# Reworked start-up staging of tables and weights, and rescheduled late fills, unholds, splits and dense layers across the engines in the DLRM tower kernel

A Trainium2 kernel in raw Bass, reviewed for correctness before it was run.

## The reference

~~~python
import numpy as np
import jax
import jax.numpy as jnp
def _softmax(x, axis=-1):
    return jax.nn.softmax(x, axis=axis)
def _gelu(x):
    return jax.nn.gelu(x, approximate=True)
def _silu(x):
    return jax.nn.silu(x)
def _sigmoid(x):
    return jax.nn.sigmoid(x)
def _layernorm(x, axis=-1, eps=1e-05):
    m = jnp.mean(x, axis=axis, keepdims=True)
    v = jnp.var(x, axis=axis, keepdims=True)
    return (x - m) / jnp.sqrt(v + eps)
def _scatter_add(tgt, idx, src, axis=0):
    return tgt.at[idx].add(src)
def _segment_sum(src, seg, n):
    return jax.ops.segment_sum(src, seg, n)
kernel_name = 'mk_dlrm_tower_d1_rec_r8_702ea5'
def setup_inputs(seed: int=0):
    np.random.seed(seed)
    _w = jnp.asarray
    def _rec_inputs():
        import jax
        import jax.numpy as jnp
        _tk = jax.random.key(seed)
        ids = jnp.stack([jax.random.randint(jax.random.fold_in(_tk, 200 + f), (2048,), 0, v, jnp.int32) for f, v in enumerate([1250, 12500, 1250, 125000, 1250, 1250, 1000, 1000, 12500, 1000, 1000, 1000, 1000, 1250, 12500, 1000, 1000, 12500, 12500, 1000, 12500, 1250, 1000, 1250, 1250, 12500])], axis=1)
        tbl_0 = 0.05 * jax.random.normal(jax.random.fold_in(_tk, 500 + 0), (1250, 128), jnp.float32)
        tbl_1 = 0.05 * jax.random.normal(jax.random.fold_in(_tk, 500 + 1), (12500, 128), jnp.float32)
        tbl_2 = 0.05 * jax.random.normal(jax.random.fold_in(_tk, 500 + 2), (1250, 128), jnp.float32)
        tbl_3 = 0.05 * jax.random.normal(jax.random.fold_in(_tk, 500 + 3), (125000, 128), jnp.float32)
        tbl_4 = 0.05 * jax.random.normal(jax.random.fold_in(_tk, 500 + 4), (1250, 128), jnp.float32)
        tbl_5 = 0.05 * jax.random.normal(jax.random.fold_in(_tk, 500 + 5), (1250, 128), jnp.float32)
        tbl_6 = 0.05 * jax.random.normal(jax.random.fold_in(_tk, 500 + 6), (1000, 128), jnp.float32)
        tbl_7 = 0.05 * jax.random.normal(jax.random.fold_in(_tk, 500 + 7), (1000, 128), jnp.float32)
        tbl_8 = 0.05 * jax.random.normal(jax.random.fold_in(_tk, 500 + 8), (12500, 128), jnp.float32)
        tbl_9 = 0.05 * jax.random.normal(jax.random.fold_in(_tk, 500 + 9), (1000, 128), jnp.float32)
        tbl_10 = 0.05 * jax.random.normal(jax.random.fold_in(_tk, 500 + 10), (1000, 128), jnp.float32)
        tbl_11 = 0.05 * jax.random.normal(jax.random.fold_in(_tk, 500 + 11), (1000, 128), jnp.float32)
        tbl_12 = 0.05 * jax.random.normal(jax.random.fold_in(_tk, 500 + 12), (1000, 128), jnp.float32)
        tbl_13 = 0.05 * jax.random.normal(jax.random.fold_in(_tk, 500 + 13), (1250, 128), jnp.float32)
        tbl_14 = 0.05 * jax.random.normal(jax.random.fold_in(_tk, 500 + 14), (12500, 128), jnp.float32)
        tbl_15 = 0.05 * jax.random.normal(jax.random.fold_in(_tk, 500 + 15), (1000, 128), jnp.float32)
        tbl_16 = 0.05 * jax.random.normal(jax.random.fold_in(_tk, 500 + 16), (1000, 128), jnp.float32)
        tbl_17 = 0.05 * jax.random.normal(jax.random.fold_in(_tk, 500 + 17), (12500, 128), jnp.float32)
        tbl_18 = 0.05 * jax.random.normal(jax.random.fold_in(_tk, 500 + 18), (12500, 128), jnp.float32)
        tbl_19 = 0.05 * jax.random.normal(jax.random.fold_in(_tk, 500 + 19), (1000, 128), jnp.float32)
        tbl_20 = 0.05 * jax.random.normal(jax.random.fold_in(_tk, 500 + 20), (12500, 128), jnp.float32)
        tbl_21 = 0.05 * jax.random.normal(jax.random.fold_in(_tk, 500 + 21), (1250, 128), jnp.float32)
        tbl_22 = 0.05 * jax.random.normal(jax.random.fold_in(_tk, 500 + 22), (1000, 128), jnp.float32)
        tbl_23 = 0.05 * jax.random.normal(jax.random.fold_in(_tk, 500 + 23), (1250, 128), jnp.float32)
        tbl_24 = 0.05 * jax.random.normal(jax.random.fold_in(_tk, 500 + 24), (1250, 128), jnp.float32)
        tbl_25 = 0.05 * jax.random.normal(jax.random.fold_in(_tk, 500 + 25), (12500, 128), jnp.float32)
        _rk = jax.random.fold_in(_tk, 7)
        r_dense_x = -0.000514642 + 1.00011 * jax.random.normal(jax.random.fold_in(_rk, 101), (2048, 128), jnp.float32)
        W_top1 = 0.0456912 * jax.random.normal(jax.random.fold_in(_tk, 801), (479, 512), jnp.float32)
        W_top2 = 0.0441942 * jax.random.normal(jax.random.fold_in(_tk, 802), (512, 256), jnp.float32)
        W_top3 = 0.0625 * jax.random.normal(jax.random.fold_in(_tk, 803), (256, 1), jnp.float32)
        b_top1 = jnp.zeros((512,), jnp.float32)
        b_top2 = jnp.zeros((256,), jnp.float32)
        return (r_dense_x, ids, tbl_0, tbl_1, tbl_2, tbl_3, tbl_4, tbl_5, tbl_6, tbl_7, tbl_8, tbl_9, tbl_10, tbl_11, tbl_12, tbl_13, tbl_14, tbl_15, tbl_16, tbl_17, tbl_18, tbl_19, tbl_20, tbl_21, tbl_22, tbl_23, tbl_24, tbl_25, W_top1, b_top1, W_top2, b_top2, W_top3)
    r_dense_x, ids, tbl_0, tbl_1, tbl_2, tbl_3, tbl_4, tbl_5, tbl_6, tbl_7, tbl_8, tbl_9, tbl_10, tbl_11, tbl_12, tbl_13, tbl_14, tbl_15, tbl_16, tbl_17, tbl_18, tbl_19, tbl_20, tbl_21, tbl_22, tbl_23, tbl_24, tbl_25, W_top1, b_top1, W_top2, b_top2, W_top3 = _rec_inputs()
    def _L0_rec_setup():
        import jax, jax.numpy as jnp
        import numpy as np
        F = 26
        D = 128
        B = 2048
        _TRIU_I, _TRIU_J = np.triu_indices(F + 1, k=1)
        _TRIU_I = jnp.asarray(_TRIU_I)
        _TRIU_J = jnp.asarray(_TRIU_J)
        key = jax.random.key(seed)
        k1, k2 = jax.random.split(key)
        sparse_x = jax.random.normal(k1, (B, F, D), dtype=jnp.float32)
        dense_x = jax.random.normal(k2, (B, D), dtype=jnp.float32)
        return {'sparse_x': sparse_x, 'dense_x': dense_x}
    _L0_rec_all = _L0_rec_setup()
    _L0_rec_in = {k: v for k, v in _L0_rec_all.items() if k in ()}
    del _L0_rec_all
    return {'r_dense_x': r_dense_x, 'ids': ids, 'tbl_0': tbl_0, 'tbl_1': tbl_1, 'tbl_2': tbl_2, 'tbl_3': tbl_3, 'tbl_4': tbl_4, 'tbl_5': tbl_5, 'tbl_6': tbl_6, 'tbl_7': tbl_7, 'tbl_8': tbl_8, 'tbl_9': tbl_9, 'tbl_10': tbl_10, 'tbl_11': tbl_11, 'tbl_12': tbl_12, 'tbl_13': tbl_13, 'tbl_14': tbl_14, 'tbl_15': tbl_15, 'tbl_16': tbl_16, 'tbl_17': tbl_17, 'tbl_18': tbl_18, 'tbl_19': tbl_19, 'tbl_20': tbl_20, 'tbl_21': tbl_21, 'tbl_22': tbl_22, 'tbl_23': tbl_23, 'tbl_24': tbl_24, 'tbl_25': tbl_25, 'W_top1': W_top1, 'b_top1': b_top1, 'W_top2': W_top2, 'b_top2': b_top2, 'W_top3': W_top3}
def reference(r_dense_x, ids, tbl_0, tbl_1, tbl_2, tbl_3, tbl_4, tbl_5, tbl_6, tbl_7, tbl_8, tbl_9, tbl_10, tbl_11, tbl_12, tbl_13, tbl_14, tbl_15, tbl_16, tbl_17, tbl_18, tbl_19, tbl_20, tbl_21, tbl_22, tbl_23, tbl_24, tbl_25, W_top1, b_top1, W_top2, b_top2, W_top3):
    import jax
    import jax.numpy as jnp
    def _L0_rec_ref(sparse_x, dense_x):
        import jax, jax.numpy as jnp
        import numpy as np
        F = 26
        D = 128
        B = 2048
        _TRIU_I, _TRIU_J = np.triu_indices(F + 1, k=1)
        _TRIU_I = jnp.asarray(_TRIU_I)
        _TRIU_J = jnp.asarray(_TRIU_J)
        combined = jnp.concatenate([sparse_x, dense_x[:, None, :]], axis=1)
        interact = jnp.einsum('bfd,bgd->bfg', combined, combined)
        return interact[:, _TRIU_I, _TRIU_J]
    e = jnp.stack([tbl_0[ids[:, 0]], tbl_1[ids[:, 1]], tbl_2[ids[:, 2]], tbl_3[ids[:, 3]], tbl_4[ids[:, 4]], tbl_5[ids[:, 5]], tbl_6[ids[:, 6]], tbl_7[ids[:, 7]], tbl_8[ids[:, 8]], tbl_9[ids[:, 9]], tbl_10[ids[:, 10]], tbl_11[ids[:, 11]], tbl_12[ids[:, 12]], tbl_13[ids[:, 13]], tbl_14[ids[:, 14]], tbl_15[ids[:, 15]], tbl_16[ids[:, 16]], tbl_17[ids[:, 17]], tbl_18[ids[:, 18]], tbl_19[ids[:, 19]], tbl_20[ids[:, 20]], tbl_21[ids[:, 21]], tbl_22[ids[:, 22]], tbl_23[ids[:, 23]], tbl_24[ids[:, 24]], tbl_25[ids[:, 25]]], axis=1)
    z = _L0_rec_ref(e, r_dense_x)
    z = z.reshape(z.shape[0], -1)
    h = jnp.concatenate([z, r_dense_x], axis=1)
    h = jnp.maximum(h @ W_top1 + b_top1, 0.0)
    h = jnp.maximum(h @ W_top2 + b_top2, 0.0)
    y = h @ W_top3
    return y
_drawn_inputs = setup_inputs
def setup_inputs(seed=0):
    import zlib
    import numpy as np
    out = dict(_drawn_inputs(seed))
    spreads = {'b_top1': (0.0, 0.1), 'b_top2': (0.0, 0.1)}
    factors = {}
    for name, (base, spread) in spreads.items():
        noise = np.random.default_rng([zlib.crc32(name.encode()), seed]).standard_normal(out[name].shape)
        drawn = base * np.exp(spread * noise) if base else spread * noise
        out[name] = jnp.asarray(drawn.astype(out[name].dtype))
    for name, factor in factors.items():
        out[name] = (out[name] * factor).astype(out[name].dtype)
    return out
~~~

## The kernel before

This version passed the check below.

~~~python
from contextlib import ExitStack
import concourse.bass as bass
from concourse import mybir
F32 = mybir.dt.float32
F32R = mybir.dt.float32r
I32 = mybir.dt.int32
ALU = mybir.AluOpType
ACT = mybir.ActivationFunctionType
B, D, F = 2048, 128, 26
NF = F + 1
H1, H2 = 512, 256
P = 128
SLOT = 32
TILE = P
PAIR = 2 * TILE
STEPS = B // PAIR
S4 = P // SLOT
GROUPS = TILE // S4
JB = 7
JS = S4 * JB
GW = 256
SETG = 4
SETS = GROUPS // SETG
N1, N2 = H1 // P, H2 // P
OH_FIELDS = (6, 7, 9, 10, 11, 12)
OH_ROWS = 1000
KT = 8
OH_P = OH_ROWS // KT
KH = KT // 2
NOH = len(OH_FIELDS)
ITEMS = [list(range(i, min(NOH, i + 2))) for i in range(0, NOH, 2)]
NI = len(ITEMS)
FILLS = [(i, k, 4 // len(tb)) for i, tb in enumerate(ITEMS) for k in range(0, KT, 4 // len(tb))]
NFILL = len(FILLS)
BUFS = 3
EARLY = NI - 1
EARLY_T = ITEMS[EARLY - 1][-1] + 1
AHEAD = 9
GATHERED = tuple(f for f in range(F) if f not in OH_FIELDS)
NG = len(GATHERED)
XS = NG
OS = NG + 1
SLOT_OF = GATHERED + (F,) + OH_FIELDS
QF = 4
QUAD_SLOTS = [range(XS, XS + 1)] + [range(v, v + QF) for v in range(0, NG, QF)]
QUADS = len(QUAD_SLOTS)
assert NG % QF == 0 and QUADS % 2 == 0 and NFILL % BUFS == 0 and NFILL == 12 and AHEAD == SETS + 1
LATE = [("quad", 0), ("quad", 1), ("fill", 9), ("quad", 2), ("fill", 10), ("quad", 3), ("fill", 11), ("quad", 4),
        ("quad", 5)]
ALL_FILLS = [("fill", h) for h in range(AHEAD)]
L1_PARTS = SETS - 1
def tower_kernel(nc, x, ids, ids_oh, gathered, oh_tables, w1_pairs, w1_dense, w2, w3, b1, b2, out):
    ctx = ExitStack()
    with ctx:
        sb = lambda name, shape, dt=F32: ctx.enter_context(nc.sbuf_tensor(name, shape, dt))
        ps = lambda name, shape: ctx.enter_context(nc.psum_tensor(name, shape, F32))
        sem = lambda name: ctx.enter_context(nc.semaphore(name))
        ident = sb("ident", [P, P])
        first_row_i = sb("first_row_i", [P, 1], I32)
        first_row = sb("first_row", [P, 1])
        tab = sb("tab", [P, NOH, 2, KT, D], F32R)
        w1_sb = sb("w1_sb", [P, 2, JB + 1, H1], F32R)
        w2_sb = sb("w2_sb", [P, 2, N1, H2], F32R)
        w3_sb = sb("w3_sb", [P, N2])
        b1_sb = sb("b1_sb", [P, N1])
        b2_sb = sb("b2_sb", [P, N2])
        idx = [sb(f"idx{u}", [P, F], I32) for u in range(2)]
        rows = [sb(f"rows{u}", [P, NG + 1, D]) for u in range(2)]
        ids_b = sb("ids_b", [P, NOH, PAIR])
        onehot = [sb(f"onehot{r}", [P, 4 * PAIR], F32R) for r in range(BUFS)]
        emb = sb("emb", [P, GROUPS, 2, S4, SLOT], F32R)
        held = [sb("held0", [P, EARLY_T, TILE]),
                sb("held1", [P, NOH, TILE])]
        x_held = sb("x_held", [P, 2, S4, GROUPS], F32R)
        xz = sb("xz", [P, 2, 2, S4, GROUPS], F32R)
        gram = [sb(f"gram{u}", [P, JS, GROUPS]) for u in range(2)]
        zh = sb("zh", [P, 2, S4, JB, GROUPS], F32R)
        zl = sb("zl", [P, 2, S4, JB, GROUPS], F32R)
        h1 = sb("h1", [P, N1, PAIR])
        h1h = sb("h1h", [P, N1, PAIR], F32R)
        h1l = sb("h1l", [P, N1, PAIR], F32R)
        stage = sb("stage", [P, 512])
        h2 = h1[:, 0:N2, :]
        y_sb = sb("y_sb", [P, 2 * STEPS])
        y_rows = sb("y_rows", [2 * STEPS, TILE])
        turn = [nc.dram_tensor(f"turn{u}", (S4, SLOT, S4, JB * GROUPS), F32).ap() for u in range(2)]
        ps_t = [ps(f"ps_t{i}", [P, QF, TILE]) for i in range(2)]
        ps_g = [ps(f"ps_g{i}", [P, SETG, GW]) for i in range(2)]
        ps_m = [ps(f"ps_m{i}", [P, 2, PAIR]) for i in range(2)]
        consts_made = sem("consts_made")
        small_in = sem("small_in")
        chunk_in = [sem(f"chunk_in{r}") for r in range(5)]
        chunk_h = sem("chunk_h")
        chunk_l = sem("chunk_l")
        pads_zeroed = sem("pads_zeroed")
        room_seen = sem("room_seen")
        idx_in = [sem(f"idx_in{u}") for u in range(2)]
        ids_in = sem("ids_in")
        ids_less = sem("ids_less")
        x_in = [sem(f"x_in{u}") for u in range(2)]
        rows_in = [[sem(f"rows_in{u}_{k}") for k in range(QUADS)] for u in range(2)]
        onehot_made = sem("onehot_made")
        onehot_used = sem("onehot_used")
        item_out = sem("item_out")
        item_l = sem("item_l")
        held_h = sem("held_h")
        held_l = sem("held_l")
        quad_transposed = sem("quad_transposed")
        quad_h = sem("quad_h")
        quad_l = sem("quad_l")
        x_kept = sem("x_kept")
        set_done = sem("set_done")
        set_h = sem("set_h")
        set_moved = sem("set_moved")
        gram_out = [sem(f"gram_out{u}") for u in range(2)]
        z_in = [sem(f"z_in{u}") for u in range(2)]
        z_h = sem("z_h")
        z_l = sem("z_l")
        w1_done = sem("w1_done")
        h1_h = sem("h1_h")
        h1_l = sem("h1_l")
        w2_done = sem("w2_done")
        h2_made = sem("h2_made")
        w3_done = sem("w3_done")
        y_made = sem("y_made")
        y_turned = sem("y_turned")
        y_out = sem("y_out")
        block = ctx.enter_context(nc.Block())
        f32 = lambda ap: ap.bitcast(F32)
        x_t = x.rearrange("(t p) d -> t p d", p=TILE)
        ids_t = ids.rearrange("(t p) f -> t p f", p=TILE)
        ROWS_IN = 16 * QF
        fills_to = [max(h for h, f in enumerate(FILLS) if f[0] == i) + 1 for i in range(NI)]
        ends_item = {n - 1: i for i, n in enumerate(fills_to)}
        chunks = []
        for n in range(NOH):
            rows_of = oh_tables[n].rearrange("(p k) d -> p k d", k=KT)
            for a in range(2):
                ks = slice(KH * a, KH * (a + 1))
                chunks.append((rows_of[:, ks, :], OH_P, tab[0:OH_P, n, 0, ks, :], tab[0:OH_P, n, 1, ks, :]))
        TAB_CHUNKS = len(chunks)
        for jj in range(JB + 1):
            src = w1_pairs[:, jj, :] if jj < JB else w1_dense
            chunks.append((src, P, w1_sb[:, 0, jj, :], w1_sb[:, 1, jj, :]))
        for a in range(2):
            cs = slice(a * N1 // 2, (a + 1) * N1 // 2)
            chunks.append((w2[:, cs, :], P, w2_sb[:, 0, cs, :], w2_sb[:, 1, cs, :]))
        STAGES = [t[:].rearrange("p a b -> p (a b)")[:, 0:512] for t in (gram[0], gram[1])]
        STAGES += [h1[:, 2 * x:2 * x + 2, :].rearrange("p a b -> p (a b)") for x in range(2)] + [stage[:]]
        NS = len(STAGES)
        def staged(c):
            _, parts, hi, _ = chunks[c]
            at = STAGES[c % NS][0:parts, :]
            return at if len(hi.shape) == 2 else at.rearrange("p (a b) -> p a b", a=hi.shape[1])
        def weights_beside(h):
            n = len(chunks) - TAB_CHUNKS
            return range(TAB_CHUNKS + n * h // NFILL, TAB_CHUNKS + n * (h + 1) // NFILL)
        def by_vector(part, a, b):
            return emb[:, :, part, :, a:b].rearrange("p g s f -> p f g s")
        def grouped(ap):
            return ap.rearrange("p f (g s) -> p f g s", s=S4)
        def columns(h):
            _, _, kb = FILLS[h]
            return onehot[h % BUFS][0:OH_P, :].rearrange("p (k n b) -> p k n b", k=kb, b=PAIR)
        @block.gpsimd
        def _(pool):
            nc.gpsimd.memset(ident[:], 0.0).then_inc(consts_made, 1)
            pool.wait_ge(consts_made, 1)
            nc.gpsimd.affine_select(out=ident[:], in_=ident[:], compare_op=ALU.not_equal, fill=1.0, base=0,
                                    pattern=[[-1, P]], channel_multiplier=1).then_inc(consts_made, 1)
            nc.gpsimd.iota(first_row_i[:], pattern=[[1, 1]], base=0, channel_multiplier=-KT).then_inc(consts_made, 1)
            def gather(t, first):
                for u in range(2):
                    pool.wait_ge(idx_in[u], 16 * t + 16)
                    for k in range(1, QUADS):
                        if not first:
                            pool.wait_ge(quad_transposed, 2 * QUADS * t - 2 * QUADS + QUADS * u + k + 1)
                            pool.sem_inc(room_seen, 1)
                        for v in QUAD_SLOTS[k]:
                            f = GATHERED[v]
                            pool.indirect_dma_start(
                                out=rows[u][:, v, :], out_offset=None, in_=gathered[v],
                                in_offset=bass.IndirectOffsetOnAxis(ap=idx[u][:, f:f + 1], axis=0),
                            ).then_inc(rows_in[u][k], 16)
            gather(0, True)
            with pool.Fori(1, STEPS) as t:
                gather(t, False)
        @block.sync
        def _(sp):
            def load_idx(t, u, first):
                if not first:
                    sp.wait_ge(rows_in[u][QUADS - 1], ROWS_IN * t)
                sp.dma_start(idx[u][:], ids_t[2 * t + u]).then_inc(idx_in[u], 16)
            def load_x(t, u, first):
                if not first:
                    sp.wait_ge(quad_transposed, 2 * QUADS * t - 2 * QUADS + QUADS * u + 1)
                sp.dma_start(rows[u][:, XS, :], x_t[2 * t + u]).then_inc(x_in[u], 16)
            def load_ids(t, first):
                if not first:
                    sp.wait_ge(onehot_made, NFILL * t)
                sp.dma_start(ids_b[:].bitcast(I32), ids_oh[:, bass.ts(t, PAIR)].partition_broadcast(P)
                             ).then_inc(ids_in, 16)
            def spread(t, u):
                sp.wait_ge(set_moved, 2 * SETS * t + SETS * (u + 1))
                for s in range(S4):
                    sp.dma_start(turn[u][:, :, s, :].rearrange("q i c -> i q c"),
                                 gram[u][SLOT * s:SLOT * (s + 1), :, :].rearrange("i (q j) g -> i q (j g)", q=S4)
                                 ).then_inc(gram_out[u], 16)
            def gather_z(t, u, first):
                if not first and u == 0:
                    sp.wait_ge(w1_done, 2 * t)
                sp.wait_ge(gram_out[u], 16 * S4 * t + 16 * S4)
                sp.dma_start(f32(zl[:, u]).rearrange("p s j g -> p (s j g)"),
                             turn[u].rearrange("q i s c -> (q i) (s c)")).then_inc(z_in[u], 16)
            def step(t, first, last):
                if not last:
                    load_idx(t + 1, 0, False)
                if not first:
                    spread(t - 1, 1)
                    gather_z(t - 1, 1, False)
                if not last:
                    load_x(t + 1, 0, False)
                    load_ids(t + 1, False)
                    load_idx(t + 1, 1, False)
                spread(t, 0)
                gather_z(t, 0, first)
                if not last:
                    load_x(t + 1, 1, False)
            load_idx(0, 0, True)
            load_ids(0, True)
            load_idx(0, 1, True)
            for u in range(2):
                load_x(0, u, True)
            for c, (src, _, _, _) in enumerate(chunks):
                if c >= NS:
                    sp.wait_ge(chunk_l, c - NS + 1)
                sp.dma_start(staged(c), src).then_inc(chunk_in[c % NS], 16)
            step(0, True, False)
            with sp.Fori(1, STEPS - 1) as t:
                step(t, False, False)
            step(STEPS - 1, False, True)
            spread(STEPS - 1, 1)
            gather_z(STEPS - 1, 1, False)
            sp.wait_ge(y_made, STEPS + 1)
            sp.dma_start(out.rearrange("(t p) o -> t (p o)", p=TILE), y_rows[:]).then_inc(y_out, 16)
            sp.wait_ge(y_out, 16)
        @block.scalar
        def _(act):
            def chunk(c):
                act.wait_ge(chunk_in[c % NS], 16 * (c // NS + 1))
                nc.scalar.copy(chunks[c][2], staged(c)).then_inc(chunk_h, 1)
            def less(t):
                act.wait_ge(ids_in, 16 * t + 16)
                nc.scalar.activation(ids_b[:], ids_b[:].bitcast(I32), ACT.Identity,
                                     bias=first_row[:, 0:1]).then_inc(ids_less, 1)
            def item(t, i):
                act.wait_ge(onehot_used, NFILL * t + fills_to[i])
                a, n = ITEMS[i][0], len(ITEMS[i])
                nc.scalar.copy(held[1][:, a:a + n, :], ps_m[i % 2][:, 0:n, TILE:PAIR])
                src = ps_m[i % 2][:, 0:n, 0:TILE]
                if i < EARLY:
                    nc.scalar.copy(held[0][:, a:a + n, :], src).then_inc(item_out, 1)
                else:
                    nc.scalar.copy(by_vector(0, OS + a, OS + a + n), grouped(src)).then_inc(item_out, 1)
            def unhold(t, u):
                act.wait_ge(item_out, NI * t + (NI if u else EARLY))
                n = held[u].shape[1]
                nc.scalar.copy(by_vector(0, OS, OS + n), grouped(held[u][:])).then_inc(held_h, 1)
            def quad(t, u, k):
                m = QUADS * u + k
                act.wait_ge(quad_transposed, 2 * QUADS * t + m + 1)
                a, n = QUAD_SLOTS[k][0], len(QUAD_SLOTS[k])
                nc.scalar.copy(by_vector(0, a, a + n), grouped(ps_t[m % 2][:, 0:n])).then_inc(quad_h, 1)
            def move_set(t, u, c, first):
                act.wait_ge(set_done, 2 * SETS * t + SETS * u + c + 1)
                if c == 0 and not first:
                    act.wait_ge(gram_out[u], 16 * S4 * t)
                for s in range(S4):
                    ss = slice(SLOT * s, SLOT * (s + 1))
                    last = nc.scalar.activation(
                        gram[u][ss, 0:NF, SETG * c:SETG * (c + 1)].rearrange("p j g -> p g j"),
                        ps_g[c % 2][ss, :, JS * s:JS * s + NF], ACT.Copy, scale=0.5)
                last.then_inc(set_h, 1)
            def split_z(t, u):
                act.wait_ge(z_in[u], 16 * t + 16)
                nc.scalar.copy(zh[:, u], f32(zl[:, u])).then_inc(z_h, 1)
            def layer1(t, bank):
                act.wait_ge(w1_done, 2 * t + bank + 1)
                for i in range(2):
                    n = 2 * bank + i
                    for to in (h1, h1h):
                        last = nc.scalar.activation(to[:, n, :], ps_m[bank][:, i, :], ACT.Relu, bias=b1_sb[:, n:n + 1])
                    last.then_inc(h1_h, 1)
            def layer2(t):
                act.wait_ge(w2_done, t + 1)
                for n in range(N2):
                    last = nc.scalar.activation(h2[:, n, :], ps_m[0][:, n, :], ACT.Relu, bias=b2_sb[:, n:n + 1])
                last.then_inc(h2_made, 1)
            def step(t, first, last):
                if not first:
                    act.wait_ge(set_done, 2 * SETS * t)
                    act.wait_ge(x_kept, 2 * t)
                    act.wait_ge(held_l, 2 * t)
                    unhold(t, 0)
                for what, k in (ALL_FILLS if first else []) + LATE:
                    if what == "quad":
                        quad(t, 0, k)
                    elif k in ends_item:
                        item(t, ends_item[k])
                        if first and ends_item[k] == EARLY - 1:
                            unhold(t, 0)
                    if first and what == "fill":
                        for c in weights_beside(k):
                            chunk(c)
                if first:
                    act.wait_ge(chunk_l, len(chunks))
                if not first:
                    split_z(t - 1, 1)
                for c in range(SETS):
                    move_set(t, 0, c, first)
                    if c == 2 and not last:
                        less(t + 1)
                    if c == 4 and not first:
                        layer1(t - 1, 0)
                act.wait_ge(x_kept, 2 * t + 1)
                for k in range(QUADS):
                    quad(t, 1, k)
                    if k == 1:
                        unhold(t, 1)
                        if not first:
                            layer1(t - 1, 1)
                if not first:
                    layer2(t - 1)
                for c in range(SETS):
                    move_set(t, 1, c, first)
                    if not last and c == fills_to[0] + 1:
                        act.wait_ge(held_l, 2 * t + 2)
                        item(t + 1, 0)
                if not last:
                    item(t + 1, EARLY - 1)
                split_z(t, 0)
            for dst, src in ((b1_sb, b1), (b2_sb, b2), (w3_sb, w3)):
                act.dma_start(dst[:], src).then_inc(small_in, 16)
            act.wait_ge(consts_made, 4)
            less(0)
            for c in range(TAB_CHUNKS):
                chunk(c)
            act.wait_ge(small_in, 48)
            step(0, True, False)
            with act.Fori(1, STEPS - 1) as t:
                step(t, False, False)
            step(STEPS - 1, False, True)
            split_z(STEPS - 1, 1)
            layer1(STEPS - 1, 0)
            layer1(STEPS - 1, 1)
            layer2(STEPS - 1)
        @block.vector
        def _(dve):
            def chunk(c):
                dve.wait_ge(chunk_h, c + 1)
                _, _, hi, lo = chunks[c]
                nc.vector.tensor_tensor(lo, staged(c), f32(hi), ALU.subtract).then_inc(chunk_l, 1)
            def fill(t, h, first):
                i, k0, kb = FILLS[h]
                if h == 0:
                    dve.wait_ge(ids_less, t + 1)
                if h >= BUFS or not first:
                    dve.wait_ge(onehot_used, NFILL * t + h - BUFS + 1)
                for k in range(kb):
                    a, n = ITEMS[i][0], len(ITEMS[i])
                    last = nc.vector.tensor_scalar(columns(h)[:, k], ids_b[0:OH_P, a:a + n, :], float(k0 + k), None,
                                                   ALU.is_equal)
                last.then_inc(onehot_made, 1)
            def item(t, i):
                dve.wait_ge(item_out, NI * t + i + 1)
                a, n = OS + ITEMS[i][0], OS + ITEMS[i][-1] + 1
                nc.vector.tensor_tensor(by_vector(1, a, n), grouped(ps_m[i % 2][:, 0:n - a, 0:TILE]),
                                        f32(by_vector(0, a, n)), ALU.subtract).then_inc(item_l, 1)
            def unhold(t, u):
                dve.wait_ge(held_h, 2 * t + u + 1)
                n = held[u].shape[1]
                nc.vector.tensor_tensor(by_vector(1, OS, OS + n), grouped(held[u][:]), f32(by_vector(0, OS, OS + n)),
                                        ALU.subtract).then_inc(held_l, 1)
            def quad(t, u, k):
                m = QUADS * u + k
                a, n = QUAD_SLOTS[k][0], QUAD_SLOTS[k][-1] + 1
                dve.wait_ge(quad_h, 2 * QUADS * t + m + 1)
                nc.vector.tensor_tensor(by_vector(1, a, n), grouped(ps_t[m % 2][:, 0:n - a]), f32(by_vector(0, a, n)),
                                        ALU.subtract).then_inc(quad_l, 1)
            def keep_x(t, u):
                dve.wait_ge(quad_l, 2 * QUADS * t + QUADS * u + 1)
                to = xz[:, :, 1] if u else x_held[:]
                nc.vector.tensor_copy(to.rearrange("p h s g -> p g h s"), f32(emb[:, :, :, :, XS])).then_inc(x_kept, 1)
            def unhold_x(t, first):
                if not first:
                    dve.wait_ge(w1_done, 2 * t)
                dve.wait_ge(x_kept, 2 * t + 1)
                nc.vector.tensor_copy(xz[:, :, 0], f32(x_held[:]))
            def move_set(t, u, c):
                dve.wait_ge(set_h, 2 * SETS * t + SETS * u + c + 1)
                for s in range(S4):
                    ss = slice(SLOT * s, SLOT * (s + 1))
                    to = gram[u][ss, 0:NF, SETG * c:SETG * (c + 1)].rearrange("p j g -> p g j")
                    last = nc.vector.tensor_tensor(to, ps_g[c % 2][ss, :, JS * (S4 + s):JS * (S4 + s) + NF], to, ALU.add)
                last.then_inc(set_moved, 1)
            def split_z(t, u):
                dve.wait_ge(z_h, 2 * t + u + 1)
                nc.vector.tensor_tensor(zl[:, u], f32(zl[:, u]), f32(zh[:, u]), ALU.subtract).then_inc(z_l, 1)
            def layer1(t, bank):
                for n in range(2 * bank, 2 * bank + 2):
                    dve.wait_ge(h1_h, N1 * t + n + 1)
                    nc.vector.tensor_tensor(h1l[:, n, :], h1[:, n, :], f32(h1h[:, n, :]), ALU.subtract).then_inc(h1_l, 1)
            def keep_y(t):
                dve.wait_ge(w3_done, t + 1)
                nc.vector.tensor_copy(y_sb[:, bass.ts(t, 2)], ps_m[1][:, 0, 0:2]).then_inc(y_made, 1)
            def step(t, first, last):
                if first:
                    for h in range(BUFS):
                        fill(t, h, True)
                else:
                    unhold(t, 0)
                    fill(t, NFILL - 1, False)
                for what, k in (ALL_FILLS if first else []) + LATE:
                    if what == "quad":
                        quad(t, 0, k)
                        continue
                    if k + BUFS < NFILL:
                        fill(t, k + BUFS, first)
                    if k in ends_item and k >= AHEAD:
                        item(t, ends_item[k])
                    if first and k == fills_to[EARLY - 1] - 1:
                        unhold(t, 0)
                    if first:
                        for c in weights_beside(k):
                            chunk(c)
                keep_x(t, 0)
                if first:
                    for u in range(2):
                        nc.vector.memset(gram[u][:, NF:JS, :], 0.0)
                if not first:
                    split_z(t - 1, 1)
                for c in range(SETS):
                    move_set(t, 0, c)
                    if c == 4 and not first:
                        layer1(t - 1, 0)
                    if c in (3, 4, 5) and not last:
                        fill(t + 1, c - 3, False)
                for k in range(QUADS):
                    quad(t, 1, k)
                    if k == 1:
                        unhold(t, 1)
                        if not first:
                            layer1(t - 1, 1)
                unhold_x(t, first)
                keep_x(t, 1)
                for c in range(SETS):
                    move_set(t, 1, c)
                    if not last and c > 0:
                        fill(t + 1, c + BUFS - 1, False)
                    if c == 3 and not first:
                        keep_y(t - 1)
                if not last:
                    fill(t + 1, SETS + BUFS - 1, False)
                split_z(t, 0)
            nc.vector.memset(f32(emb[:, :, :, :, NF:SLOT].rearrange("p g h s f -> p (g h s) f")), 0.0
                             ).then_inc(pads_zeroed, 1)
            dve.wait_ge(consts_made, 3)
            nc.vector.tensor_copy(first_row[:], first_row_i[:]).then_inc(consts_made, 1)
            for c in range(TAB_CHUNKS):
                chunk(c)
            step(0, True, False)
            with dve.Fori(1, STEPS - 1) as t:
                step(t, False, False)
            step(STEPS - 1, False, True)
            split_z(STEPS - 1, 1)
            layer1(STEPS - 1, 0)
            layer1(STEPS - 1, 1)
            keep_y(STEPS - 1)
            dve.wait_ge(y_turned, 1)
            nc.vector.tensor_copy(y_rows[:].rearrange("t (g s) -> t s g", s=S4),
                                  ps_t[0][0:2 * STEPS, 0, :].rearrange("t (s g) -> t s g", s=S4)).then_inc(y_made, 1)
        @block.tensor
        def _(pe):
            def fill(t, h, first):
                i, k0, kb = FILLS[h]
                if h == 0 and not first:
                    pe.wait_ge(h2_made, t - 1)
                if i == 1 and h == fills_to[0] and not first:
                    pe.wait_ge(y_made, t - 1)
                if i >= 2 and h == fills_to[i - 1]:
                    pe.wait_ge(item_out, NI * t + i - 1)
                pe.wait_ge(onehot_made, NFILL * t + h + 1)
                for k in range(kb):
                    for n, tb in enumerate(ITEMS[i]):
                        for part in range(2):
                            last = nc.tensor.matmul(ps_m[i % 2][:, n, :], tab[0:OH_P, tb, part, k0 + k, :],
                                                    columns(h)[:, k, n, :], start=(k0, k, n, part) == (0, 0, 0, 0),
                                                    stop=(k0 + k, n, part) == (KT - 1, len(ITEMS[i]) - 1, 1),
                                                    skip_group_check=True)
                last.then_inc(onehot_used, 1)
            def quad(t, u, k, first):
                m = QUADS * u + k
                if m >= 2 or not first:
                    pe.wait_ge(quad_l, 2 * QUADS * t + m - 1)
                if k == 0:
                    pe.wait_ge(x_in[u], 16 * t + 16)
                else:
                    pe.wait_ge(rows_in[u][k], ROWS_IN * t + ROWS_IN)
                for i, v in enumerate(QUAD_SLOTS[k]):
                    last = nc.tensor.transpose(ps_t[m % 2][:, i, :], rows[u][:, v, :], ident[:])
                last.then_inc(quad_transposed, 1)
            def products(t, u, c, first):
                if c == 0:
                    pe.wait_ge(quad_l, 2 * QUADS * t + QUADS * (u + 1))
                    pe.wait_ge(held_l, 2 * t + u + 1)
                    if u == 0:
                        pe.wait_ge(item_l, (NI - EARLY) * t + NI - EARLY)
                if c >= 2 or u == 1 or not first:
                    pe.wait_ge(set_moved, 2 * SETS * t + SETS * u + c - 1)
                for i in range(SETG):
                    g = SETG * c + i
                    last = nc.tensor.matmul(ps_g[c % 2][:, i, 0:2 * S4 * JS],
                                            emb[:, g, 0].rearrange("p s f -> p (s f)"),
                                            emb[:, g, :, :, 0:JS].rearrange("p h s f -> p (h s) f"),
                                            start=True, stop=True)
                last.then_inc(set_done, 1)
            def terms(w, blocks, n):
                cols = slice(P * n, P * (n + 1))
                return [(w[:, wp, b, cols], v[vp]) for wp, vp in ((0, 0), (0, 1), (1, 0)) for b, v in enumerate(blocks)]
            z_blocks = [[v[:, :, :, jj, :].rearrange("p u s g -> p (u s) g") for v in (zh, zl)] for jj in range(JB)]
            z_blocks.append([xz[:, h].rearrange("p u s g -> p (u s g)") for h in range(2)])
            L1 = [(n, i, *lr) for n in range(N1) for i, lr in enumerate(terms(w1_sb, z_blocks, n))]
            per_block = len(L1) // N1
            def layer1(t, part, parts):
                if part == 0:
                    pe.wait_ge(z_l, 2 * t + 2)
                    pe.wait_ge(x_kept, 2 * t + 2)
                for n, i, lhs, rhs in L1[part * len(L1) // parts:(part + 1) * len(L1) // parts]:
                    last = nc.tensor.matmul(ps_m[n // 2][:, n % 2, :], lhs, rhs, start=i == 0, stop=i == per_block - 1)
                    if n % 2 and i == per_block - 1:
                        last.then_inc(w1_done, 1)
            def layer2(t, n):
                if n == 0:
                    pe.wait_ge(h1_l, N1 * t + N1)
                tt = terms(w2_sb, [(h1h[:, c, :], h1l[:, c, :]) for c in range(N1)], n)
                for i, (lhs, rhs) in enumerate(tt):
                    last = nc.tensor.matmul(ps_m[0][:, n, :], lhs, rhs, start=i == 0, stop=i == len(tt) - 1)
                if n == N2 - 1:
                    last.then_inc(w2_done, 1)
            def layer3(t):
                pe.wait_ge(h2_made, t + 1)
                for u in range(2):
                    for n in range(N2):
                        last = nc.tensor.matmul(ps_m[1][:, 0, u:u + 1], h2[:, n, TILE * u:TILE * (u + 1)],
                                                w3_sb[:, n:n + 1], start=n == 0, stop=n == N2 - 1)
                last.then_inc(w3_done, 1)
            def step(t, first, last):
                for what, k in (ALL_FILLS if first else []) + LATE:
                    if what == "quad":
                        quad(t, 0, k, first)
                    elif what == "fill":
                        if first and FILLS[k][1] == 0:
                            pe.wait_ge(chunk_l, 2 * ITEMS[FILLS[k][0]][-1] + 2)
                        fill(t, k, True)
                for c in range(SETS):
                    if 2 <= c and not first:
                        layer1(t - 1, c - 2, L1_PARTS)
                    products(t, 0, c, first)
                for k in range(QUADS):
                    quad(t, 1, k, first)
                    if k == 1 and not first:
                        layer1(t - 1, L1_PARTS - 1, L1_PARTS)
                    if k in (3, 5) and not first:
                        layer2(t - 1, k // 5)
                for c in range(SETS):
                    products(t, 1, c, first)
                    if not last and c > 0:
                        fill(t + 1, c - 1, first)
                    if c == 3 and not first:
                        layer3(t - 1)
                if not last:
                    fill(t + 1, SETS - 1, first)
                    fill(t + 1, SETS, first)
            pe.wait_ge(consts_made, 3)
            pe.wait_ge(pads_zeroed, 1)
            pe.wait_ge(small_in, 48)
            step(0, True, False)
            pe.wait_ge(chunk_l, len(chunks))
            with pe.Fori(1, STEPS - 1) as t:
                step(t, False, False)
            step(STEPS - 1, False, True)
            layer1(STEPS - 1, 0, 1)
            for n in range(N2):
                layer2(STEPS - 1, n)
            layer3(STEPS - 1)
            pe.wait_ge(y_made, STEPS)
            nc.tensor.transpose(ps_t[0][0:2 * STEPS, 0, :], y_sb[:], ident[:]).then_inc(y_turned, 1)
def kernel(**inputs):
    import numpy as np
    import concourse.bacc as bacc
    from concourse.bass_utils import run_bass_kernel_spmd
    arrays = {name: np.ascontiguousarray(a) for name, a in inputs.items()}
    arrays["ids_oh"] = np.ascontiguousarray(arrays["ids"][:, list(OH_FIELDS)].T)
    w1 = arrays.pop("W_top1")
    pairs = NF * (NF - 1) // 2
    row = np.zeros((NF, NF), np.int64)
    a, b = np.triu_indices(NF, k=1)
    row[a, b] = row[b, a] = np.arange(pairs)
    i, j = np.nonzero(~np.eye(NF, dtype=bool))
    vec = np.array(SLOT_OF)
    laid = np.zeros((S4, SLOT, JB, H1), w1.dtype)
    laid[j // JB, i, j % JB] = w1[row[vec[i], vec[j]]]
    arrays["w1_pairs"] = laid.reshape(P, JB, H1)
    arrays["w1_dense"] = np.ascontiguousarray(w1[pairs:])
    arrays["w2"] = np.ascontiguousarray(arrays.pop("W_top2").reshape(N1, P, H2).transpose(1, 0, 2))
    arrays["w3"] = np.ascontiguousarray(arrays.pop("W_top3").reshape(N2, P).T)
    arrays["b1"] = np.ascontiguousarray(arrays.pop("b_top1").reshape(N1, P).T)
    arrays["b2"] = np.ascontiguousarray(arrays.pop("b_top2").reshape(N2, P).T)
    nc = bacc.Bacc("TRN2", target_bir_lowering=False, num_devices=1)
    ap = {name: nc.dram_tensor(name, a.shape, mybir.dt.from_np(a.dtype), kind="ExternalInput").ap()
          for name, a in arrays.items()}
    out = nc.dram_tensor("y", (B, 1), F32, kind="ExternalOutput").ap()
    tower_kernel(nc, ap["r_dense_x"], ap["ids"], ap["ids_oh"], [ap[f"tbl_{f}"] for f in GATHERED],
                 [ap[f"tbl_{f}"] for f in OH_FIELDS], ap["w1_pairs"], ap["w1_dense"],
                 ap["w2"], ap["w3"], ap["b1"], ap["b2"], out)
    return run_bass_kernel_spmd(nc, [arrays], core_ids=[0]).results[0]["y"]
~~~

## The change

The start-up now stages the one-hot table chunks through ten buffers, borrowing `h1`, `stage`, `gram` and the still empty `rows[1]`, so more loads are in flight early. The conversion of W_top1 and W_top2 moves out of the first fills and into the first half's product sets. In the steady loop `unhold(t, 0)`, the last two one-hot fills, `layer1` bank 1, `layer2` and `split_z(t, 0)` move to places where their inputs should already be ready, so the engines wait less on each other.

~~~diff
--- before.py
+++ after.py
@@ -44,9 +44,9 @@
 QF = 4
 QUAD_SLOTS = [range(XS, XS + 1)] + [range(v, v + QF) for v in range(0, NG, QF)]
 QUADS = len(QUAD_SLOTS)
 assert NG % QF == 0 and QUADS % 2 == 0 and NFILL % BUFS == 0 and NFILL == 12 and AHEAD == SETS + 1
-LATE = [("quad", 0), ("quad", 1), ("fill", 9), ("quad", 2), ("fill", 10), ("quad", 3), ("fill", 11), ("quad", 4),
+LATE = [("quad", 0), ("quad", 1), ("fill", 9), ("fill", 10), ("quad", 2), ("quad", 3), ("fill", 11), ("quad", 4),
         ("quad", 5)]
 ALL_FILLS = [("fill", h) for h in range(AHEAD)]
 L1_PARTS = SETS - 1
 def tower_kernel(nc, x, ids, ids_oh, gathered, oh_tables, w1_pairs, w1_dense, w2, w3, b1, b2, out):
@@ -88,9 +88,9 @@
         ps_g = [ps(f"ps_g{i}", [P, SETG, GW]) for i in range(2)]
         ps_m = [ps(f"ps_m{i}", [P, 2, PAIR]) for i in range(2)]
         consts_made = sem("consts_made")
         small_in = sem("small_in")
-        chunk_in = [sem(f"chunk_in{r}") for r in range(5)]
+        chunk_in = [sem(f"chunk_in{r}") for r in range(10)]
         chunk_h = sem("chunk_h")
         chunk_l = sem("chunk_l")
         pads_zeroed = sem("pads_zeroed")
         room_seen = sem("room_seen")
@@ -144,18 +144,27 @@
             chunks.append((src, P, w1_sb[:, 0, jj, :], w1_sb[:, 1, jj, :]))
         for a in range(2):
             cs = slice(a * N1 // 2, (a + 1) * N1 // 2)
             chunks.append((w2[:, cs, :], P, w2_sb[:, 0, cs, :], w2_sb[:, 1, cs, :]))
-        STAGES = [t[:].rearrange("p a b -> p (a b)")[:, 0:512] for t in (gram[0], gram[1])]
-        STAGES += [h1[:, 2 * x:2 * x + 2, :].rearrange("p a b -> p (a b)") for x in range(2)] + [stage[:]]
+        STAGES = [h1[:, 2 * x:2 * x + 2, :].rearrange("p a b -> p (a b)") for x in range(2)] + [stage[:]]
+        NW = len(STAGES)
+        STAGES += [g[:].rearrange("p j g -> p (j g)")[:, 0:512] for g in gram]
+        STAGES += [rows[1][:, 4 * x:4 * x + 4, :].rearrange("p v d -> p (v d)") for x in range(NG // 4)]
         NS = len(STAGES)
+        def stage_of(c):
+            return c % NS if c < TAB_CHUNKS else (c - TAB_CHUNKS) % NW
+        def chunks_in(c):
+            before = [b for b in range(c) if stage_of(b) == stage_of(c)]
+            return len(before) + 1, before[-1] + 1 if before else 0
         def staged(c):
             _, parts, hi, _ = chunks[c]
-            at = STAGES[c % NS][0:parts, :]
+            at = STAGES[stage_of(c)][0:parts, :]
             return at if len(hi.shape) == 2 else at.rearrange("p (a b) -> p a b", a=hi.shape[1])
-        def weights_beside(h):
+        def tables_beside(h):
+            return range(2 * len(ITEMS[0]) * (h + 2) // 2, min(TAB_CHUNKS, 2 * len(ITEMS[0]) * (h + 3) // 2))
+        def weights_beside(c):
             n = len(chunks) - TAB_CHUNKS
-            return range(TAB_CHUNKS + n * h // NFILL, TAB_CHUNKS + n * (h + 1) // NFILL)
+            return range(TAB_CHUNKS + n * c // SETS, TAB_CHUNKS + n * (c + 1) // SETS)
         def by_vector(part, a, b):
             return emb[:, :, part, :, a:b].rearrange("p g s f -> p f g s")
         def grouped(ap):
             return ap.rearrange("p f (g s) -> p f g s", s=S4)
@@ -171,8 +180,11 @@
             nc.gpsimd.iota(first_row_i[:], pattern=[[1, 1]], base=0, channel_multiplier=-KT).then_inc(consts_made, 1)
             def gather(t, first):
                 for u in range(2):
                     pool.wait_ge(idx_in[u], 16 * t + 16)
+                    if first and u == 1:
+                        pool.wait_ge(chunk_l, TAB_CHUNKS)
+                        pool.sem_inc(room_seen, 1)
                     for k in range(1, QUADS):
                         if not first:
                             pool.wait_ge(quad_transposed, 2 * QUADS * t - 2 * QUADS + QUADS * u + k + 1)
                             pool.sem_inc(room_seen, 1)
@@ -221,21 +233,29 @@
                 if not last:
                     load_x(t + 1, 0, False)
                     load_ids(t + 1, False)
                     load_idx(t + 1, 1, False)
+                if first:
+                    for c in range(TAB_CHUNKS, len(chunks)):
+                        load_chunk(c)
                 spread(t, 0)
                 gather_z(t, 0, first)
                 if not last:
                     load_x(t + 1, 1, False)
+            def load_chunk(c):
+                n, before = chunks_in(c)
+                if before:
+                    sp.wait_ge(chunk_l, before)
+                sp.dma_start(staged(c), chunks[c][0]).then_inc(chunk_in[stage_of(c)], 16)
             load_idx(0, 0, True)
+            load_chunk(0)
             load_ids(0, True)
-            load_idx(0, 1, True)
-            for u in range(2):
-                load_x(0, u, True)
-            for c, (src, _, _, _) in enumerate(chunks):
-                if c >= NS:
-                    sp.wait_ge(chunk_l, c - NS + 1)
-                sp.dma_start(staged(c), src).then_inc(chunk_in[c % NS], 16)
+            for c in range(1, TAB_CHUNKS):
+                load_chunk(c)
+                if c == 4:
+                    load_idx(0, 1, True)
+                    load_x(0, 0, True)
+            load_x(0, 1, True)
             step(0, True, False)
             with sp.Fori(1, STEPS - 1) as t:
                 step(t, False, False)
             step(STEPS - 1, False, True)
@@ -246,9 +266,9 @@
             sp.wait_ge(y_out, 16)
         @block.scalar
         def _(act):
             def chunk(c):
-                act.wait_ge(chunk_in[c % NS], 16 * (c // NS + 1))
+                act.wait_ge(chunk_in[stage_of(c)], 16 * chunks_in(c)[0])
                 nc.scalar.copy(chunks[c][2], staged(c)).then_inc(chunk_h, 1)
             def less(t):
                 act.wait_ge(ids_in, 16 * t + 16)
                 nc.scalar.activation(ids_b[:], ids_b[:].bitcast(I32), ACT.Identity,
@@ -300,25 +320,26 @@
                 if not first:
                     act.wait_ge(set_done, 2 * SETS * t)
                     act.wait_ge(x_kept, 2 * t)
                     act.wait_ge(held_l, 2 * t)
-                    unhold(t, 0)
                 for what, k in (ALL_FILLS if first else []) + LATE:
                     if what == "quad":
                         quad(t, 0, k)
+                        if k == 1 and not first:
+                            unhold(t, 0)
                     elif k in ends_item:
                         item(t, ends_item[k])
                         if first and ends_item[k] == EARLY - 1:
                             unhold(t, 0)
-                    if first and what == "fill":
-                        for c in weights_beside(k):
-                            chunk(c)
                 if first:
-                    act.wait_ge(chunk_l, len(chunks))
+                    act.wait_ge(chunk_l, TAB_CHUNKS)
                 if not first:
                     split_z(t - 1, 1)
                 for c in range(SETS):
                     move_set(t, 0, c, first)
+                    if first:
+                        for w in weights_beside(c):
+                            chunk(w)
                     if c == 2 and not last:
                         less(t + 1)
                     if c == 4 and not first:
                         layer1(t - 1, 0)
@@ -326,25 +347,27 @@
                 for k in range(QUADS):
                     quad(t, 1, k)
                     if k == 1:
                         unhold(t, 1)
-                        if not first:
-                            layer1(t - 1, 1)
-                if not first:
-                    layer2(t - 1)
+                    if k == 3 and not first:
+                        layer1(t - 1, 1)
                 for c in range(SETS):
                     move_set(t, 1, c, first)
+                    if c == 1 and not first:
+                        layer2(t - 1)
+                    if c == 3:
+                        split_z(t, 0)
                     if not last and c == fills_to[0] + 1:
                         act.wait_ge(held_l, 2 * t + 2)
                         item(t + 1, 0)
                 if not last:
                     item(t + 1, EARLY - 1)
-                split_z(t, 0)
             for dst, src in ((b1_sb, b1), (b2_sb, b2), (w3_sb, w3)):
                 act.dma_start(dst[:], src).then_inc(small_in, 16)
             act.wait_ge(consts_made, 4)
+            chunk(0)
             less(0)
-            for c in range(TAB_CHUNKS):
+            for c in range(1, TAB_CHUNKS):
                 chunk(c)
             act.wait_ge(small_in, 48)
             step(0, True, False)
             with act.Fori(1, STEPS - 1) as t:
@@ -417,22 +440,24 @@
                 if first:
                     for h in range(BUFS):
                         fill(t, h, True)
                 else:
-                    unhold(t, 0)
-                    fill(t, NFILL - 1, False)
+                    fill(t, NFILL - 2, False)
                 for what, k in (ALL_FILLS if first else []) + LATE:
                     if what == "quad":
                         quad(t, 0, k)
+                        if k == 1 and not first:
+                            unhold(t, 0)
+                            fill(t, NFILL - 1, False)
                         continue
                     if k + BUFS < NFILL:
                         fill(t, k + BUFS, first)
                     if k in ends_item and k >= AHEAD:
                         item(t, ends_item[k])
                     if first and k == fills_to[EARLY - 1] - 1:
                         unhold(t, 0)
                     if first:
-                        for c in weights_beside(k):
+                        for c in tables_beside(k):
                             chunk(c)
                 keep_x(t, 0)
                 if first:
                     for u in range(2):
@@ -440,34 +465,36 @@
                 if not first:
                     split_z(t - 1, 1)
                 for c in range(SETS):
                     move_set(t, 0, c)
+                    if first:
+                        for w in weights_beside(c):
+                            chunk(w)
                     if c == 4 and not first:
                         layer1(t - 1, 0)
                     if c in (3, 4, 5) and not last:
                         fill(t + 1, c - 3, False)
                 for k in range(QUADS):
                     quad(t, 1, k)
                     if k == 1:
                         unhold(t, 1)
-                        if not first:
-                            layer1(t - 1, 1)
+                    if k == 3 and not first:
+                        layer1(t - 1, 1)
                 unhold_x(t, first)
                 keep_x(t, 1)
                 for c in range(SETS):
                     move_set(t, 1, c)
                     if not last and c > 0:
                         fill(t + 1, c + BUFS - 1, False)
                     if c == 3 and not first:
                         keep_y(t - 1)
-                if not last:
-                    fill(t + 1, SETS + BUFS - 1, False)
-                split_z(t, 0)
+                    if c == 3:
+                        split_z(t, 0)
             nc.vector.memset(f32(emb[:, :, :, :, NF:SLOT].rearrange("p g h s f -> p (g h s) f")), 0.0
                              ).then_inc(pads_zeroed, 1)
             dve.wait_ge(consts_made, 3)
             nc.vector.tensor_copy(first_row[:], first_row_i[:]).then_inc(consts_made, 1)
-            for c in range(TAB_CHUNKS):
+            for c in range(2 * len(ITEMS[0])):
                 chunk(c)
             step(0, True, False)
             with dve.Fori(1, STEPS - 1) as t:
                 step(t, False, False)
@@ -569,12 +596,14 @@
                 for k in range(QUADS):
                     quad(t, 1, k, first)
                     if k == 1 and not first:
                         layer1(t - 1, L1_PARTS - 1, L1_PARTS)
-                    if k in (3, 5) and not first:
-                        layer2(t - 1, k // 5)
+                    if k == 5 and not first:
+                        layer2(t - 1, 0)
                 for c in range(SETS):
                     products(t, 1, c, first)
+                    if c == 1 and not first:
+                        layer2(t - 1, 1)
                     if not last and c > 0:
                         fill(t + 1, c - 1, first)
                     if c == 3 and not first:
                         layer3(t - 1)
~~~

## The check

The check is the build for the chip, then a run in the instruction-level simulator with its race detector on. The run must end, and the outputs must be finite and agree with the reference within bounds. The ways it can end:

A. it passes
B. a data race: two accesses to the same memory (SBUF, PSUM or DRAM) that nothing orders, a PSUM bank conflict among them
C. a semaphore race: a wait that different increments can meet, or an increment or clear that is not ordered with a wait and can change what the wait sees
D. deadlock or hang: instructions wait on each other for ever, whether the build finds the cycle, the simulator stops, or the run times out
E. NaN or inf turns up in an output or on the way
F. wrong values: finite, but they differ from the reference by more than the check allows
G. a read of memory that was never written or still holds another tile's data, or an access out of bounds
H. the build refuses the kernel: no space, an operand or instruction that the hardware rules do not allow, or a check of the builder such as low-precision accumulation
I. the chip stops the program with an error

## The review, before the run

**Staging buffers (most changed).** There are 22 chunks, 12 of them tables. `STAGES` has 3 + 2 + 5 = 10 entries, which matches `range(10)` for `chunk_in`.
- Tables use stages 0..9, 0, 1. Weights use `(c - TAB_CHUNKS) % NW`, so 0, 1, 2, 0, and so on.
- `chunks_in` gives (2,1) for chunk 10, (2,2) for 11, (3,11) for 12, (3,12) for 13, (2,3) for 14, (4,13) for 15 and, for 21, a wait of 19. Each reload waits for the `chunk_l` of that stage's last user. That follows ACT's read through `chunk_h`, so each `chunk_in` has one DMA in flight.

**Chunk coverage.** DVE does 0..3 up front. `tables_beside` gives 4-5, 6-7, 8-9, 10-11, then empty ranges. `weights_beside` gives 1, 1, 1, 2, 1, 1, 1, 2 = 10 chunks. ACT and DVE use the same order, so the counts match. PE's waits of 4, 8 and 12 for the three items are met in time.

**Borrowed memory.**
- `rows[1]` slots 0..19 hold chunks 5..9. The first gather into them waits `pool.wait_ge(chunk_l, TAB_CHUNKS)`. `load_x(0, 1)` writes slot 20, outside the stages.
- `gram` holds chunks 3 and 4. ACT waits `chunk_l` 12 before `move_set`. The DVE memset covers columns 864..895, outside 0..511.
- `h1` holds weights during step 0. It is first written by `layer1(0, 0)` in step 1, behind `w1_done`, which PE reaches only after `pe.wait_ge(chunk_l, len(chunks))`.

**Deadlock at start-up (least trusted place).** ACT blocks on chunk 12 after `move_set(0,0,0)`. SP loads it only after `load_idx(1,1)`, which needs the second gather, which needs `chunk_l` = 12. DVE reaches 12 beside fill 3, before any product. SP's other waits there are `rows_in[0][5]` 64, `quad_transposed` 1 and `onehot_made` 12. None needs ACT beyond that point. Later weight loads need only earlier `chunk_l` values. `load_ids(1)` precedes them, so `less(1)` at c == 2 is served.

**One-hot ring.** For step t+1, DVE makes fills 0..2 in the first half, 3..9 in the second, 10 at the start of step t+1 and 11 after quad 1. That is twelve, in order. Fill 10 waits `onehot_used` 12(t+1)+8 and fill 11 waits 12(t+1)+9. PE meets both with fills 7 and 8 at the end of step t. `load_ids` still waits for all twelve before `ids_b` is overwritten.

**unhold(t, 0).** It follows ACT's waits on `set_done`, `x_kept` and `held_l`. `held[0]` is not rewritten until `item(t+1, 0)`, behind `held_l` 2t+2. Products wait `held_l` 2t+1. `not first` prevents a second unhold in step 0.

**layer1 bank 1 and layer2.**
- PE finishes `layer1` at k == 1. ACT and DVE consume bank 1 at k == 3.
- PE quad 5 needs `quad_l` only through quad 3, then `layer2(t-1, 0)` waits `h1_l` 4t. There is no cycle.
- `layer2(t-1, 1)` precedes `fill(t+1, 0)` at c == 1. That fill waits `h2_made`, which ACT raises after `move_set(t,1,1)`. Nothing else touches `ps_m[0]` between the two halves.
- `layer3` and `keep_y` at c == 3 follow, and fill 4 waits `y_made`. The `h2` alias of `h1` is written only after `h1_l`, then PE, then `w2_done`.

**split_z(t, 0) at c == 3.** It waits `z_in[0]`. SP gets there after `set_moved` 16t+8 and `w1_done` 2t, both already reachable, so neither ACT nor DVE blocks its own supply. `zh` and `zl` are no longer read by `layer1(t-1)`. `z_h` and `z_l` keep the order (t,0), (t,1). Reuse of `turn` stays behind the split and `set_moved`.

**Last step.** No t+1 fills are made. `layer1(7)` follows `layer3(6)` on PE and `z_l` 16, which DVE raises after `keep_y(6)`.

**Shapes, numerics, resources.** Each stage is 512 contiguous fp32, and the 125-partition views match. The arithmetic and accumulation starts are unchanged. The change adds five semaphores and no SBUF or PSUM.

A 0.87, B 0.04, C 0.02, D 0.03, E 0.005, F 0.015, G 0.01, H 0.005, I 0.005.

Forecast: A

## The result

The version passed the check.

## Which parts matter

Each of these was run through the same check:

- the change without its part at lines 175 to 250 (from `for k in range(1, QUADS):`) of the kernel before: failed with a data race ("RaceCondition: Single-core race (core 0) / WRITE(rows1) without proper synchronization with prior op WRITE(rows1) that updates chunk_in5 to 16, but this WRITE only waited on chunk_in5 >= 0. Both are SDMA packets (numbered per (queue, engine) ring, over the whole run, in the order their producers registered them): prior is packets on HWDGE queue of SP (qSPDynamicHW) engines 0,1,2,3,4 (#10 on engine 0); current is packets on SWDGE queue 0 (qPoolDynamic) engines 0,1,2,3,4,5,6,7,8,9,10,11,12,13,14,15 (#20 on engine 0): different DMA queues, and nothing but a")
- the change without its part at lines 304 to 321 (from `unhold(t, 0)`) of the kernel before: was refused by the build ("IndexError: list index out of range /   line 267, in tower_kernel: @block.scalar /   line 371, in _: step(0, True, False)")

## Why

**Table chunks borrowed into `rows[1]`.** Stages 5 to 9 are slots of `rows[1]`, which SP fills and Pool later overwrites with the second gather. The order is `pool.wait_ge(chunk_l, TAB_CHUNKS)`. `chunk_l` is raised by DVE in chunk order, each time after the `chunk_h` wait. At 12 every table stage has therefore landed and been read by both ACT and DVE.

A run bears on this place. Without the part at lines 175 to 250 the check reports `WRITE(rows1) without proper synchronization with prior op WRITE(rows1) that updates chunk_in5 to 16`. Chunk 5 is the first to use stage 5, the first four slots of `rows[1]`. That part also holds SP's load order and ACT's `chunk_in` wait. The run does not remove the Pool wait alone, but that wait is the line that orders the named pair.

**Which trips convert weights.** `weights_beside` now divides by `SETS`, so its argument must stay in 0..7. Over those values it yields chunks 12 to 21 once each.

Without the part at lines 304 to 321, ACT still calls it with fill numbers. Fill 8 gives `range(22, 23)`, one past the 22 chunks, and the build stops with `IndexError: list index out of range`. That run shows only that the ACT loop and the new split belong together. It never reaches the simulator, so it says nothing about the moved `unhold` or the smaller `chunk_l` wait.

**No cycle at start-up.** By reading:
- ACT waits `act.wait_ge(chunk_l, TAB_CHUNKS)` before its first `move_set`. DVE reaches 12 beside fill 3, before any `move_set`.
- The old bound, `len(chunks)`, would hang here. In code order DVE converts its first weight chunk after `move_set(0, 0, 0)`, and that waits for ACT's `set_h`. Not run.
- SP puts `load_ids(t + 1, False)` ahead of the weight loads, so the ids that `less(1)` waits for at `c == 2` do not depend on them.

**Reused stages.** `load_chunk` waits `sp.wait_ge(chunk_l, before)`, where `before` comes from the last earlier chunk in that stage. Chunk 12 waits for 11, chunk 14 for 3, chunk 21 for 19. Each `chunk_in` semaphore therefore has one DMA in flight. ACT's `16 * chunks_in(c)[0]` can only be met by that chunk's load.

**`h1` and `gram` as stages.** `h1` is first written as a layer output behind `w1_done`. PE raises that only after `pe.wait_ge(chunk_l, len(chunks))`. `gram` holds chunks 3 and 4, which are finished when ACT passes its wait of 12.

**The steady loop.**
- DVE makes fills 0 to 2, then 3 to 9, then 10, then 11: twelve per step. Fills 10 and 11 need `onehot_used` 12t+8 and 12t+9, and PE supplies both by fill 8 at the end of the previous step.
- `layer2(t - 1, 1)` stands before `fill(t + 1, 0)` in PE's code. That fill waits `h2_made`, which ACT raises after `move_set(t, 1, 1)`, whose products PE has already issued.
- `split_z(t, 0)` writes `zh` after `z_in[0]`. SP issues that load behind `w1_done` 2t, when the previous layer 1 has finished reading.

**Not settled.** No run isolates the moved `unhold`, `layer1`, `layer2` or `split_z`, nor the new `LATE` order. The full pass shows only that they hold together. Nothing shown measures whether the change is faster.

## On a chip

No chip run is shown, so speed and behaviour on silicon are open. The ordering between DMA paths that a partial run broke rests on a full completion count followed by the `chunk_l` wait. The Trainium skill's "DMA: Bandwidth & Descriptors" gives the full completion count as the ordering an author has, since DMAs from different issuers share engines and are not ordered by them.

## The review in hindsight

The forecast was right. The deciding step was following each borrowed buffer to its next owner: "The first gather into them waits `pool.wait_ge(chunk_l, TAB_CHUNKS)`". The run without the part holding that line failed with a race on exactly that buffer.

The second step that held was listing the chunks per trip ("1, 1, 1, 2, 1, 1, 1, 2 = 10 chunks"). The other run broke on that count when ACT kept passing fill numbers.

The review named start-up deadlock as the least trusted place and closed it by naming SP's waits and where DVE reaches 12. Neither run exercises that place beyond the pass itself.

One line is thin: "Reuse of `turn` stays behind the split and `set_moved`" gives no counts, though the change moves `split_z(t, 0)` without altering the counts of those waits.

## What to carry to other kernels

When a start-up load borrows a buffer that another engine fills later, find that engine's first write and the wait in front of it. The steady-loop guard can be skipped on the first trip, as `if not first` is here. When a helper that splits work over a loop gets a new divisor, list its ranges for every value each caller passes. When conversions move later, check that no engine still waits for their full count before the code that makes them.
